# A change to a kernel

A Trainium2 kernel in raw Bass. Each change is traced through the code before it is run; then its result is given, and at the end why.

## The inputs

The reference program's inputs, by name, type and shape:

~~~text
x: float32 [6250, 128]
src: int32 [206250]
dst: int32 [206250]
edge_attr_128: float32 [206250, 128]
edge_attr_64: float32 [206250, 64]
L0_gnn_W1: float32 [3, 128, 128]
L0_gnn_b1: float32 [3, 128]
L0_gnn_g_mlp: float32 [3, 128]
L0_gnn_be_mlp: float32 [3, 128]
L0_gnn_W2: float32 [3, 128, 128]
L0_gnn_b2: float32 [3, 128]
L0_gnn_g_out: float32 [3, 128]
L0_gnn_be_out: float32 [3, 128]
L1_gnn_W_proj_w: float32 [128, 192]
L1_gnn_W_proj_b: float32 [128]
L1_gnn_attn_vec: float32 [4, 32]
L1_gnn_W_out_w: float32 [128, 128]
L1_gnn_W_out_b: float32 [128]
L1_gnn_ln_gamma: float32 [128]
L1_gnn_ln_beta: float32 [128]
~~~

## The kernel

This version passes the check below. Parts that the changes do not touch are left out, as marked.

~~~python
import numpy as np
import concourse.bass as bass
from concourse import mybir
from contextlib import ExitStack
F32 = mybir.dt.float32
I32 = mybir.dt.int32
ALU = mybir.AluOpType
ACT = mybir.ActivationFunctionType
AX = mybir.AxisListType
P = 128
EPS = 1e-5
BIG = 1.0e38
class Link:
    def __init__(self, engine, sem, start=0):
        self.engine, self.sem, self.start, self.n = engine, sem, start, 0
    def step(self, instruction):
        instruction.then_inc(self.sem, 1)
        self.n += 1
        self.engine.wait_ge(self.sem, self.start + self.n)
def gnn_program(nc, x, src, dst, ea128, ea64, W1, b1, g_mlp, be_mlp, W2, b2, g_out, be_out,
                Wproj, bproj, attn, Wout, bout, gamma, beta, out):
    N, D = x.shape
# ... lines 23 to 25 left out
    H, HD = attn.shape
    assert D == P and H * HD == P and EF * 2 == P
    J = 8
    GE = J * P
    G = -(-E // GE)
    assert G % 2 == 0
# ... lines 32 to 34 left out
    assert RP > 0
    EP = G * GE
    NOWHERE = -1000000
    WIN = 64
# ... lines 39 to 44 left out
    NB = 4
    SF = EP // P
    SLAST = E - (P - 1) * SF
    assert 0 < SLAST
    DH = D + H
    AW = max(NP + WIN, SF * H, NT * DH)
    K = 4
    B = G // K
    R = G % K
    assert B >= 3 and R > 0 and R % 2 == 0
    RING = 3
    NW = -(-NP // WIN)
    UN = max(d for d in range(1, 9) if NT % d == 0)
# ... lines 58 to 70 left out
    with ctx:
# ... lines 72 to 79 left out
        ring = sb("ring", [P, max(2 * NP, RING * K * GE)])
# ... lines 81 to 92 left out
        lgc = sb("lgc", [P, RING, K * J * H])
        exc = sb("exc", [P, RING, K * J * H])
# ... lines 95 to 97 left out
        ident = sb("ident", [P, P])
# ... lines 99 to 132 left out
        assert AW + 2 * SF + 3 <= max(2 * NP, RING * K * GE)
        dedge = ring[:, AW:AW + SF + 2].bitcast(I32)
        cap = ring[:, AW + SF + 2:AW + 2 * SF + 3]
        lgs = sb("lgs", [P, K * J, H])
        mxs = sb("mxs", [P, K * J, H])
        caps = sb("caps", [P, K * J + 1])
        capf = sb("capf", [H, 1])
        pair = sb("pair", [P, 2, H])
        rows = sb("rows", [H, 2, P])
        carry = sb("carry", [H, P + 2])
        carried = sb("carried", [P, H])
        mlast = sb("mlast", [H, 1])
        top = sb("top", [H, 1])
        fac = sb("fac", [H, 1])
        facp = sb("facp", [P, 1])
# ... lines 148 to 154 left out
        wps = [pb(f"wps{i}", [P, 512]) for i in range(2)]
# ... lines 156 to 164 left out
        def load_edges(sp, tile, t, g, s_done, s_rest, rest):
            F = t.shape[1]
            if isinstance(g, int) and g == G - 1:
# ... lines 168 to 186 left out
        def layer_norm(v, link, s_v, s_a, s_n, src3, dst3):
            with v.Fori(0, NT // UN) as b:
                for u in range(UN):
                    last = nc.vector.bn_stats(lnst[:, bass.ds(b * UN + u, 1), :].rearrange("p t s -> p (t s)"),
                                              src3[:, bass.ds(b * UN + u, 1), :].rearrange("p t d -> p (t d)"))
            link.step(v.drain())
            me, ve, mo, vo = (lnst[:, :, i] for i in (1, 2, 4, 5))
            link.step(nc.vector.tensor_tensor(dif[:, :], me, mo, ALU.subtract))
            link.step(nc.vector.tensor_tensor(dif[:, :], dif[:, :], dif[:, :], ALU.mult))
            link.step(nc.vector.tensor_tensor(var[:, :], ve, vo, ALU.add))
            link.step(nc.vector.tensor_scalar(var[:, :], var[:, :], 1.0 / D, EPS, ALU.mult, ALU.add))
            nc.vector.scalar_tensor_tensor(var[:, :], dif[:, :], 0.25, var[:, :], ALU.mult, ALU.add).then_inc(s_v, 1)
            link.step(nc.vector.tensor_tensor(nmr[:, :], me, mo, ALU.add))
            v.wait_ge(s_a, 1)
            link.step(nc.vector.reciprocal(var[:, :], var[:, :]))
            link.step(nc.vector.scalar_tensor_tensor(nmr[:, :], nmr[:, :], -0.5, var[:, :], ALU.mult, ALU.mult))
# ... lines 203 to 209 left out
        def flag_on(engine):
            return engine.value_load(flagi[0:1, 0:1], min_val=0, max_val=1)
# ... lines 212 to 224 left out
        with nc.Block() as block:
            @block.sync
            def _(sp):
# ... lines 228 to 233 left out
                for tab, arr in ((srci, src), (dsti, dst)):
                    sp.dma_start(tab[:, 0:(G - 1) * J].rearrange("p (g j) -> p g j", j=J),
                                 arr[0:(G - 1) * GE].rearrange("(g p j) -> p g j", p=P, j=J)).then_inc(s_ld, 16)
                    last = tab[:, (G - 1) * J:G * J]
                    sp.dma_start(last[0:RP, :], arr[(G - 1) * GE:(G - 1) * GE + RP * J
                                                    ].rearrange("(p j) -> p j", j=J)).then_inc(s_ld, 16)
                    if RJ:
                        sp.dma_start(last[RP:RP + 1, 0:RJ], arr[E - RJ:E].unsqueeze(0)).then_inc(s_ld, 16)
# ... lines 242 to 289 left out
            def _(v):
                link = Link(v, s_l0)
                v.wait_ge(s_io, 12)
                nc.vector.tensor_scalar(ident[:, :], rampi[:, :], 0.0, None, ALU.is_equal).then_inc(s_c0, 1)
# ... lines 294 to 297 left out
                link.step(nc.vector.memset(we2[:, :, :], 0.0))
                v.wait_ge(s_x, 16 * ROWS)
                layer_norm(v, link, s_v0, s_a0, s_nt0, xres[:, :, :], bN)
                assert link.n == LN0 + 1
                v.wait_ge(s_ld, 16 * LOADS)
                link.step(nc.vector.tensor_copy(dloc[:, :], dsti[:, :]))
                nc.vector.tensor_copy(dmiss[:, :], dsti[:, :])
                v.wait_ge(s_t0, CH + 1)
                link.step(nc.vector.tensor_tensor(
                    dloc[:, :].rearrange("p (g j) -> p g j", j=J), dloc[:, :].rearrange("p (g j) -> p g j", j=J),
                    wps[0][:, 0:G].unsqueeze(2).to_broadcast([P, G, J]), ALU.subtract))
                inside = cap[:, 0:G * J]
                link.step(nc.vector.tensor_scalar(inside, dloc[:, :], 0.0, None, ALU.is_ge))
                link.step(nc.vector.scalar_tensor_tensor(inside, dloc[:, :], float(WIN), inside, ALU.is_lt, ALU.mult))
                link.step(nc.vector.scalar_tensor_tensor(dmiss[:, :], inside, float(NOWHERE), dmiss[:, :],
                                                         ALU.mult, ALU.add))
                link.step(nc.vector.tensor_scalar(inside, dmiss[:, :], 0.0, None, ALU.is_ge))
                link.step(nc.vector.tensor_reduce(bad[:, 0:1], inside, AX.X, ALU.add))
                v.wait_ge(s_de, 16 * 5)
                link.step(nc.vector.tensor_tensor(cap[:, :], dedge[:, 1:SF + 2], dedge[:, 0:SF + 1], ALU.is_lt))
                link.step(nc.vector.memset(cap[0:1, 0:1], 0.0))
                link.step(nc.vector.tensor_reduce(bad[:, 1:2], cap[:, :], AX.X, ALU.add))
                nc.vector.tensor_tensor(bad[:, 0:1], bad[:, 0:1], bad[:, 1:2], ALU.add).then_inc(s_c0, 1)
                v.wait_ge(s_t0, CH + 3)
                nc.vector.tensor_scalar(flagi[:, :], wps[0][0:1, 511:512], 1.0, None, ALU.min)
                nc.vector.tensor_copy(pcols[:, :], wps[1][:, 0:6 * L])
# ... lines 324 to 341 left out
            def _(pe):
                pe.wait_ge(s_c0, 1)
                for c, (o, w) in enumerate(chunks):
# ... lines 345 to 347 left out
                    for t in range(w // P):
                        last = nc.tensor.transpose(nps[:, c % NB, t * P:(t + 1) * P], bN[:, o // P + t, :],
                                                   ident[:, :])
                    last.then_inc(s_t0, 1)
# ... lines 352 to 354 left out
                nc.tensor.matmul(wps[0][:, 0:G], ones[0:1, :], firsts, start=True, stop=True).then_inc(s_t0, 1)
                pe.wait_ge(s_ld, 16 * LOADS)
                nc.tensor.transpose(wps[1][:, 0:6 * L], params[:, :], ident[0:6 * L, 0:6 * L])
                nc.tensor.transpose(tps[0][:, 0:P], wp[:, 0:D], ident[:, :])
                nc.tensor.transpose(tps[0][:, P:2 * P], wp[:, D:D + 2 * EF], ident[:, :])
                nc.tensor.transpose(tps[0][:, 2 * P:3 * P], wo[:, :], ident[:, :])
                nc.tensor.transpose(tps[1][:, 0:H], selh[:, :], ident[0:H, 0:H]).then_inc(s_t0, 1)
                pe.wait_ge(s_c0, 2)
                nc.tensor.matmul(wps[0][0:1, 511:512], bad[:, 0:1], onec[:, :], start=True, stop=True).then_inc(s_t0, 1)
# ... lines 364 to 391 left out
        g_idx, g_row, g_edge, g_msg, g_relu = (sem(f"g_{x}") for x in ("idx", "row", "edge", "msg", "relu"))
# ... lines 393 to 395 left out
        LINKS = 8
        def general_window(v, q, w, s_hot_, s_win_, s_acc_, sums, credit=0):
# ... lines 398 to 401 left out
            for sums_, product, n in sums:
# ... lines 403 to 406 left out
        with nc.Block() as block:
            @block.sync
            def _(sp):
# ... lines 410 to 413 left out
                with sp.Fori(0, L) as l:
# ... lines 415 to 429 left out
                    sp.nop(nofuse=True)
                    with sp.If(flag > 0):
                        sp.wait_ge(s_acc[1], (l + 1) * PAIRS + 1)
                        sp.nop(nofuse=True)
# ... lines 434 to 438 left out
                    sp.nop(nofuse=True)
# ... lines 440 to 442 left out
            def _(p):
                flag = flag_on(p)
                with p.Fori(0, L) as l:
                    p.wait_ge(s_tab, (l + 1) * (ROWS * 16))
                    p.nop(nofuse=True)
                    with p.Fori(0, PAIRS) as k:
                        for s in range(2):
                            p.wait_ge(s_idx[s], l * PAIRS + k + 1)
                            p.nop(nofuse=True)
# ... lines 452 to 456 left out
                    with p.If(flag > 0):
                        with p.Fori(0, G) as g:
                            p.wait_ge(g_idx, l * G + g + 1)
                            p.nop(nofuse=True)
# ... lines 461 to 464 left out
                    p.nop(nofuse=True)
            @block.vector
            def _(v):
# ... lines 468 to 477 left out
                nc.vector.tensor_scalar(cap[:, :], cap[:, :], -2.0 * BIG, BIG, ALU.mult, ALU.add).then_inc(s_cap, 1)
                with v.Fori(0, L) as l:
                    link = Link(v, s_l1, l * LINKS)
                    v.wait_ge(s_bv, l * 6 + 1)
                    v.nop(nofuse=True)
# ... lines 483 to 488 left out
                    with v.Fori(0, PAIRS) as k:
                        for s in range(2):
# ... lines 491 to 510 left out
                            nc.vector.tensor_tensor(acc[:, bass.ds(first, WIN)], wps[s][:, 0:WIN],
                                                    acc[:, bass.ds(first, WIN)], ALU.add).then_inc(s_acc[s], 1)
                    v.nop(nofuse=True)
                    with v.If(flag > 0):
                        with v.Fori(0, G) as g:
# ... lines 516 to 525 left out
                            with v.Fori(0, NW) as w:
                                q = m * NW + w
                                general_window(v, q, w, g_hot, g_win, g_acc, [(acc, wps[0], P)])
                    v.nop(nofuse=True)
                    for half in range(2):
                        for c, (o, w) in enumerate(chunks):
                            if half == 0:
                                v.wait_ge(s_z1e, l * CH + c + 1)
                                last = nc.vector.bn_stats(stats[:, c, :], zbuf[:, o:o + real[c]])
                            else:
# ... lines 536 to 539 left out
                                last = nc.vector.bn_stats(stats[:, c, :], acc[:, o:o + real[c]])
                        link.step(last)
                        v.nop(nofuse=True)
                        link.step(nc.vector.bn_aggr(mv[:, :], stats[:, :, :].rearrange("p c s -> p (c s)")))
                        nc.vector.tensor_scalar(std[:, :], mv[:, 1:2], EPS, None, ALU.add).then_inc(s_bv, 1)
                        v.wait_ge(s_ba, l * 2 + half + 1)
                        link.step(nc.vector.reciprocal(std[:, :], std[:, :]))
# ... lines 547 to 549 left out
                        link.step(nc.vector.scalar_tensor_tensor(shf[:, :], mv[:, 0:1], -1.0, scl[:, :],
# ... lines 551 to 553 left out
                    assert link.n == LINKS
# ... lines 555 to 579 left out
            def _(pe):
# ... lines 581 to 584 left out
                with pe.Fori(0, L) as l:
                    for c, (o, w) in enumerate(chunks):
# ... lines 587 to 589 left out
                        for t in range(w // P):
                            last = nc.tensor.transpose(nps[:, c % NB, t * P:(t + 1) * P],
                                                       acc[:, o + t * P:o + (t + 1) * P], ident[:, :])
                        last.then_inc(s_tp, 1)
                    with pe.Fori(0, PAIRS) as k:
                        for s in range(2):
# ... lines 596 to 599 left out
                            for j in range(J):
                                last = nc.tensor.matmul(wps[s][:, 0:WIN], msg[:, s, j * D:(j + 1) * D],
                                                        hot[:, s, j, :], start=(j == 0), stop=(j == J - 1))
                            last.then_inc(s_win[s], 1)
                    for s in range(2):
                        pe.wait_ge(s_acc[s], (l + 1) * PAIRS + 1)
                    pe.nop(nofuse=True)
                    with pe.If(flag > 0):
                        with pe.Fori(0, G) as g:
                            pe.wait_ge(g_relu, l * G + g + 1)
                            pe.nop(nofuse=True)
                            with pe.Fori(0, NW) as w:
                                pe.wait_ge(g_hot, (l * G + g) * NW + w + 1)
                                for j in range(J):
                                    last = nc.tensor.matmul(wps[0][:, 0:WIN], msg[:, 0, j * D:(j + 1) * D],
                                                            hot[:, 0, j, :], start=(j == 0), stop=(j == J - 1))
                                last.then_inc(g_win, 1)
                        pe.wait_ge(g_acc, (l + 1) * (G * NW))
                        pe.nop(nofuse=True)
# ... lines 619 to 645 left out
        with nc.Block() as block:
# ... lines 647 to 656 left out
            def project2(pe, c):
# ... lines 658 to 661 left out
                for t in range(w // P):
# ... lines 663 to 666 left out
                    nc.tensor.matmul(wps[c % 2][:, t * H:(t + 1) * H], acc[:, o + t * P:o + (t + 1) * P],
                                     wna[:, :], start=True, stop=False)
                    last = nc.tensor.matmul(wps[c % 2][:, t * H:(t + 1) * H], ones[:, :], bpa[:, :],
                                            start=False, stop=True)
                last.then_inc(s_p2, 1)
            @block.tensor
            def _(pe):
                for c, (o, w) in enumerate(chunks):
# ... lines 675 to 677 left out
                    for t in range(w // P):
                        last = nc.tensor.transpose(nps[:, c % NB, t * P:(t + 1) * P],
                                                   acc[:, o + t * P:o + (t + 1) * P], ident[:, :])
                    last.then_inc(s_t2, 1)
                pe.wait_ge(s_r2, CH)
                for c, (o, w) in enumerate(chunks):
# ... lines 684 to 686 left out
                    for t in range(w // P):
                        last = nc.tensor.transpose(nps[:, c % 2, t * P:(t + 1) * P], bN[:, o // P + t, :],
                                                   ident[:, :])
                    last.then_inc(s_u2, 1)
# ... lines 691 to 694 left out
            def _(v):
                link = Link(v, s_l2)
                for c, (o, w) in enumerate(chunks):
                    v.wait_ge(s_t2, c + 1)
                    nc.vector.tensor_tensor(xres[:, o // P:(o + w) // P, :],
                                            nps[:, c % NB, 0:w].rearrange("p (t d) -> p t d", d=D),
                                            xres[:, o // P:(o + w) // P, :], ALU.add).then_inc(s_r2, 1)
                v.wait_ge(s_r2, CH)
                layer_norm(v, link, s_v2, s_a2, s_n2, xres[:, :, :], bN)
                for c, (o, w) in enumerate(chunks):
                    v.wait_ge(s_p2, c + 1)
                    t0, t1 = o // P, (o + w) // P
                    nc.vector.tensor_copy(zX[:, t0:t1, D:DH], wps[c % 2][:, 0:(t1 - t0) * H].rearrange(
                        "p (t h) -> p t h", h=H))
                    nc.vector.tensor_copy(zX[:, t0:t1, 0:D], nps[:, 2 + c % 2, 0:w].rearrange(
                        "p (t d) -> p t d", d=D)).then_inc(s_q2, 1)
            @block.sync
            def _(sp):
                sp.wait_ge(s_r2, CH)
                sp.dma_start(xres_d[:, :], xres[:, :, :].rearrange("p t d -> p (t d)")).then_inc(s_d2, 16)
                for c in range(CH):
                    sp.wait_ge(s_q2, c + 1)
                    for t, k, n, rows_ in node_rows(table2, c):
                        sp.dma_start(rows_, zX[0:n, t:t + k, :]).then_inc(s_d2, 16)
                sp.wait_ge(s_d2, 16 * (ROWS + 1))
        s_ef = [sem(f"s_ef{i}") for i in range(K)]
        s_ft = [sem(f"s_ft{i}") for i in range(2)]
        s_fs = [sem(f"s_fs{i}") for i in range(2)]
        s_pe = [sem(f"s_pe{i}") for i in range(2)]
        s_xp = [sem(f"s_xp{i}") for i in range(2)]
        s_id3 = [sem(f"s_id3{i}") for i in range(2)]
        s_g3 = [sem(f"s_g3{i}") for i in range(2)]
        s_keep = sem("s_keep")
        s_rest3 = sem("s_rest3")
        s_lgd = sem("s_lgd")
        s_lgs = sem("s_lgs")
        s_sub = sem("s_sub")
        s_exp = sem("s_exp")
        s_exd = sem("s_exd")
        s_exc = sem("s_exc")
        s_sr = sem("s_sr")
        s_sc = sem("s_sc")
        s_sl = sem("s_sl")
        s_fp = sem("s_fp")
        s_fc = sem("s_fc")
        s_f3 = sem("s_f3")
        s_h3 = [sem(f"s_h3{i}") for i in range(2)]
        s_m3 = [sem(f"s_m3{i}") for i in range(2)]
        s_w3 = [sem(f"s_w3{i}") for i in range(2)]
        s_a3 = [sem(f"s_a3{i}") for i in range(2)]
        s_z3 = sem("s_z3")
        num = zbuf
        den = xden[0:H, :]
        gx3 = gx[:, :, :].rearrange("p s (j c) -> p s j c", c=DH)
# ... lines 749 to 773 stand in the diff
                for i in range(RING):
                    iteration(k * RING + 3 + i, i)
            for b in range(3 + LOOPS * RING, B + 3):
                iteration(b, b % RING)
        with nc.Block() as block:
            @block.sync
            def _(sp):
                flag = flag_on(sp)
                def features(b, q):
                    slot = ea[:, :, :].rearrange("p s e -> p (s e)")[:, q * J * EF:(q + 1) * J * EF]
# ... lines 784 to 790 stand in the diff
                    sp.dma_start(lg_d[bass.ds(b * (K * GE), n * GE), :].rearrange("(q p j) h -> p q (j h)", p=P, j=J),
                                 lgc[:, m, 0:n * J * H].rearrange("p (q c) -> p q c", q=n)).then_inc(s_lgd, 16)
                    sp.nop(nofuse=True)
                    with sp.If(flag > 0):
                        sp.dma_start(xp_d[bass.ds(b * (K * P), n * P), :].rearrange("(q p) c -> p q c", p=P),
                                     ring_rows(m, 0, n).rearrange("p (q c) -> p q c", q=n)).then_inc(s_keep, 16)
                        sp.wait_ge(s_keep, (b + 1) * 16)
                        sp.nop(nofuse=True)
                    sp.nop(nofuse=True)
                    f = n * J
                    sp.dma_start(caps[:, 0:f], cap_d[bass.ds(b * (K * GE), n * GE)].rearrange("(p f) -> p f", f=f)
                                 ).then_inc(s_lgs, 16)
                    with nc.allow_non_contiguous_dma(reason="one word of each partition"):
                        sp.dma_start(caps[:, f:f + 1], cap_d[bass.ds(b * (K * GE) + 1, n * GE)].rearrange(
                            "(p f) -> p f", f=f)[:, f - 1:f]).then_inc(s_lgs, 16)
                    sp.dma_start(capf[:, :], cap_d[bass.ds(b * (K * GE), 1)].partition_broadcast(H)
                                 ).then_inc(s_lgs, 16)
                    sp.wait_ge(s_lgd, (b + 1) * 16)
# ... lines 809 to 823 stand in the diff
                    for i in range(RING):
# ... lines 825 to 831 stand in the diff
                with p.Fori(0, PAIRS) as k:
                    for s in range(2):
                        p.wait_ge(s_id3[s], k + 1)
                        p.nop(nofuse=True)
                        for j in range(J):
                            nc.gpsimd.indirect_dma_start(
                                gx[:, s, j * DH:(j + 1) * DH], None, table2,
                                bass.IndirectOffsetOnAxis(ap=idx[:, s, j:j + 1], axis=0)).then_inc(s_g3[s], 16)
            @block.tensor
            def _(pe):
                for s in range(2):
                    pe.sem_inc(s_pe[s], 1)
                    pe.sem_inc(s_w3[s], 1)
                def rows_step(b, m, q):
                    s, n = q % 2, count(b, q)
                    pe.wait_ge(s_ef[q], (b + 1) * 16)
                    pe.wait_ge(s_xp[s], n + 1)
                    for t in range(J // 2):
                        last = nc.tensor.transpose(
                            tps[s][:, t * P:(t + 1) * P],
                            ea[:, :, :].rearrange("p s e -> p (s e)")[:, q * J * EF + t * P:q * J * EF + (t + 1) * P],
                            ident[:, :])
                    last.then_inc(s_ft[s], 1)
                    pe.wait_ge(s_fs[s], n + 1)
                    for t in range(J // 2):
                        nc.tensor.matmul(nps[:, 2 * s + t // 2, (t % 2) * 2 * D:(t % 2 + 1) * 2 * D],
                                         eft[:, s, t * P:(t + 1) * P], we2[:, :, :].rearrange("p a d -> p (a d)"),
                                         start=True, stop=True)
                        last = nc.tensor.matmul(tps[s][:, 2 * t * H:2 * (t + 1) * H],
# ... lines 861 to 875 stand in the diff
                        nc.tensor.matmul(wps[0][:, FACP:FACP + 1], selh[:, :], fac[:, :],
                                         start=True, stop=True).then_inc(s_fp, 1)
                def sum_step(b, m, q):
                    s, n = q % 2, count(b, q)
                    pe.wait_ge(s_h3[s], n + 1)
                    pe.wait_ge(s_m3[s], n + 1)
                    pe.wait_ge(s_a3[s], n + 1)
                    for j in range(J):
                        nc.tensor.matmul(wps[s][:, 0:WIN], msg[:, s, j * D:(j + 1) * D], hot[:, s, j, :],
                                         start=(j == 0), stop=(j == J - 1))
                    for j in range(J):
                        last = nc.tensor.matmul(wps[s][0:H, DENS:DENS + WIN],
# ... lines 888 to 894 stand in the diff
                for s in range(2):
                    v.sem_inc(s_xp[s], 1)
                    v.sem_inc(s_a3[s], 1)
                for s in range(2):
                    nc.vector.tensor_copy(idx[:, s, :], srci[:, s * J:(s + 1) * J]).then_inc(s_id3[s], 1)
                nc.vector.memset(num[:, 0:NP + WIN], 0.0)
                nc.vector.memset(mlast[:, :], -BIG)
                nc.vector.memset(carry[:, :], -BIG)
                nc.vector.memset(den, 0.0).then_inc(s_z3, 1)
                v.wait_ge(s_z3, 1)
                def rows_step(b, m, q):
                    s, n = q % 2, count(b, q)
                    v.wait_ge(s_pe[s], n + 2)
                    v.wait_ge(s_g3[s], (n + 1) * (16 * J))
                    nc.vector.tensor_tensor(ring_rows(m, q).rearrange("p (j d) -> p j d", d=D),
                                            nps[:, 2 * s:2 * s + 2, :].rearrange("p b (j d) -> p (b j) d", d=D),
                                            gx3[:, s, :, 0:D], ALU.add)
                    nc.vector.tensor_tensor(
                        lgc[:, m, q * J * H:(q + 1) * J * H].rearrange("p (j h) -> p j h", h=H),
                        tps[s][:, 0:J * H].rearrange("p (j h) -> p j h", h=H),
# ... lines 915 to 927 stand in the diff
                        for h in range(H):
                            i, o = data[:, 0:f, h], mxs[:, 0:f, h]
# ... lines 930 to 966 stand in the diff
                    v.wait_ge(s_w3[s], n + 2)
                    v.wait_ge(s_a3[1 - s], n + s + 1)
                    nc.vector.tensor_tensor(num[:, bass.ds(first, WIN)], wps[s][:, 0:WIN],
                                            num[:, bass.ds(first, WIN)], ALU.add)
                    nc.vector.tensor_tensor(den[:, bass.ds(first, WIN)], wps[s][0:H, DENS:DENS + WIN],
                                            den[:, bass.ds(first, WIN)], ALU.add).then_inc(s_a3[s], 1)
# ... lines 973 to 981 stand in the diff
                        dloc[:, bass.ds((b * K + q) * J, J)].unsqueeze(2).to_broadcast([P, J, WIN]),
                        ALU.is_equal).then_inc(s_h3[s], 1)
                    v.wait_ge(s_exc, (b + 1) * 16)
                    nc.vector.tensor_tensor(
                        msg[:, s, :].rearrange("p (q d) -> p q d", d=HD),
# ... lines 987 to 1005 stand in the diff
                def rows_step(b, m, q):
                    s, n = q % 2, count(b, q)
# ... lines 1008 to 1015 stand in the diff
                        a.wait_ge(s_sub, b * 2 + 2)
                        nc.scalar.activation(mxs[:, 0:f, :], mxs[:, 0:f, :], ACT.Exp).then_inc(s_exp, 1)
# ... lines 1018 to 1024 stand in the diff
        m_step = sem("m_step")
        m_node = sem("m_node")
        m_idx = sem("m_idx")
        m_row = sem("m_row")
        m_out = sem("m_out")
        STEPS = 6
        nodemax = rec[:, :].rearrange("p (t h) -> p t h", h=H)
        with nc.Block() as block:
            @block.sync
            def _(sp):
                flag = flag_on(sp)
                with sp.If(flag > 0):
                    with sp.Fori(0, E // CB) as c:
                        sp.wait_ge(m_free, c + 1)
                        sp.dma_start(ea[:, 0, 0:CB].bitcast(I32),
                                     dst[bass.ds(c * CB, CB)].partition_broadcast(P)).then_inc(m_load, 16)
                        sp.dma_start(ea[:, 1, 0:CB * H],
                                     lg_d[bass.ds(c * CB, CB), :].rearrange("f h -> (f h)").partition_broadcast(P)
                                     ).then_inc(m_load, 16)
                    sp.wait_ge(m_free, E // CB + 1)
                    sp.dma_start(nm_d.rearrange("(t p) h -> p t h", p=P), nodemax).then_inc(m_node, 16)
                    sp.wait_ge(m_node, 16)
                    sp.nop(nofuse=True)
                    with sp.Fori(0, G) as g:
                        sp.wait_ge(m_row, (g + 1) * (16 * J))
                        sp.dma_start(by_group(mx_d, g), lg[:, :, :].rearrange("p j h -> p (j h)")
                                     ).then_inc(m_out, 16)
                    sp.wait_ge(m_out, G * 16)
                sp.nop(nofuse=True)
            @block.gpsimd
            def _(p):
                flag = flag_on(p)
                with p.If(flag > 0):
                    p.wait_ge(m_node, 16)
                    p.nop(nofuse=True)
                    with p.Fori(0, G) as g:
                        p.wait_ge(m_idx, g + 1)
                        p.nop(nofuse=True)
                        for j in range(J):
                            nc.gpsimd.indirect_dma_start(
                                lg[:, j, :], None, nm_d,
                                bass.IndirectOffsetOnAxis(ap=idg[:, j:j + 1], axis=0)).then_inc(m_row, 16)
                p.nop(nofuse=True)
            @block.vector
            def _(v):
                flag = flag_on(v)
                with v.If(flag > 0):
                    v.sem_inc(m_free, 1)
                    nc.vector.memset(rec[:, :], -BIG)
                    with v.Fori(0, E // CB) as c:
                        v.wait_ge(m_load, (c + 1) * 32)
                        nc.vector.tensor_copy(gx[:, 0, 0:CB], ea[:, 0, 0:CB].bitcast(I32)).then_inc(m_cast, 1)
                        v.wait_ge(m_cast, c + 1)
                        v.nop(nofuse=True)
                        with v.Fori(0, NT) as t:
                            n = [(c * NT + t) * STEPS]
                            def step(i):
                                i.then_inc(m_step, 1)
                                n[0] = n[0] + 1
                                v.wait_ge(m_step, n[0])
                            step(nc.vector.tensor_scalar(gx[:, 0, CB:2 * CB], gx[:, 0, 0:CB], nodeid[:, 0:1],
                                                         2.0 * BIG, ALU.is_equal, ALU.mult))
                            step(nc.vector.tensor_scalar(gx[:, 0, CB:2 * CB], gx[:, 0, CB:2 * CB], BIG, None,
                                                         ALU.subtract))
                            step(nc.vector.tensor_tensor(
# ... lines 1090 to 1092 left out
                            step(nc.vector.tensor_reduce(blockmax[:, :], gx[:, 1, 0:CB * H].rearrange(
                                "p (h f) -> p h f", h=H), AX.X, ALU.max))
                            step(nc.vector.tensor_tensor(rec[:, bass.ds(t * H, H)], rec[:, bass.ds(t * H, H)],
                                                         blockmax[:, :], ALU.max))
                            step(nc.vector.tensor_scalar(gx[:, 0, 0:CB], gx[:, 0, 0:CB], float(P), None,
# ... lines 1098 to 1104 left out
                v.nop(nofuse=True)
# ... lines 1106 to 1112 left out
        with nc.Block() as block:
            @block.sync
            def _(sp):
# ... lines 1116 to 1122 left out
                sp.nop(nofuse=True)
            @block.vector
            def _(v):
# ... lines 1126 to 1132 left out
                v.nop(nofuse=True)
            @block.scalar
            def _(a):
# ... lines 1136 to 1139 left out
                a.nop(nofuse=True)
        h_load, h_msg, h_hot, h_win, h_acc, h_zero = (
            sem(f"h_{x}") for x in ("load", "msg", "hot", "win", "acc", "zero"))
        with nc.Block() as block:
            @block.sync
            def _(sp):
# ... lines 1146 to 1152 left out
                sp.nop(nofuse=True)
            @block.vector
            def _(v):
                flag = flag_on(v)
                with v.If(flag > 0):
# ... lines 1158 to 1161 left out
                    v.nop(nofuse=True)
                    with v.Fori(0, G) as g:
# ... lines 1164 to 1171 left out
                        v.nop(nofuse=True)
                        with v.Fori(0, NW) as w:
                            general_window(v, g * NW + w, w, h_hot, h_win, h_acc,
                                           [(num, wps[0], P), (den, tps[0], H)], credit=1)
                v.nop(nofuse=True)
            @block.tensor
            def _(pe):
                flag = flag_on(pe)
                with pe.If(flag > 0):
                    with pe.Fori(0, G) as g:
                        pe.wait_ge(h_msg, (g + 1) * 2)
                        pe.nop(nofuse=True)
                        with pe.Fori(0, NW) as w:
                            pe.wait_ge(h_hot, g * NW + w + 1)
                            for j in range(J):
                                nc.tensor.matmul(wps[0][:, 0:WIN], msg[:, 0, j * D:(j + 1) * D], hot[:, 0, j, :],
                                                 start=(j == 0), stop=(j == J - 1))
                            for j in range(J):
                                last = nc.tensor.matmul(tps[0][0:H, 0:WIN], lg[:, j, :], hot[:, 0, j, :],
                                                        start=(j == 0), stop=(j == J - 1))
                            last.then_inc(h_win, 1)
                pe.nop(nofuse=True)
# ... lines 1194 to 1212 left out
        with nc.Block() as block:
            def project(pe, c):
# ... lines 1215 to 1218 left out
                for t in range(w // P):
                    nc.tensor.matmul(wps[c % 2][:, t * P:(t + 1) * P], num[:, o + t * P:o + (t + 1) * P],
                                     woT[:, :], start=True, stop=False)
                    last = nc.tensor.matmul(wps[c % 2][:, t * P:(t + 1) * P], ones[:, :], bo[:, :],
                                            start=False, stop=True)
                last.then_inc(s_p6, 1)
# ... lines 1225 to 1232 left out
            def _(pe):
                for t in range(NT):
                    last = nc.tensor.transpose(tps[0][:, t * H:(t + 1) * H], den[0:H, t * P:(t + 1) * P],
                                               ident[0:H, 0:H])
                last.then_inc(s_k6, 1)
                pe.wait_ge(s_q6, 2)
                for c, (o, w) in enumerate(chunks):
                    if c >= 2:
                        pe.wait_ge(s_i6, c - 1)
                    for t in range(w // P):
                        last = nc.tensor.transpose(nps[0:H, c % 2, t * P:(t + 1) * P],
                                                   rec[:, (o // P + t) * H:(o // P + t + 1) * H], ident[:, :])
                    last.then_inc(s_j6, 1)
# ... lines 1246 to 1259 left out
            def _(v):
                link = Link(v, s_l6)
# ... lines 1262 to 1273 left out
                layer_norm(v, link, s_y6, s_a6, s_n6, aN, bN)
# ... lines 1275 to 1285 left out
            def _(a):
                def rows6(c):
                    o, w = chunks[c]
                    a.wait_ge(s_p6, c + 1)
                    nc.scalar.activation(acc[:, o:o + w], wps[c % 2][:, 0:w], ACT.Relu).then_inc(s_h6, 1)
# ... lines 1291 to 1325 left out
~~~

## The check

Each version is built for the chip and then run in the instruction-level simulator with its race detector on. The run must end, and the outputs must be finite and agree with the reference within bounds. A version can fail by a data race, a semaphore race, a deadlock, NaN or inf, wrong values, a read of memory that it has not written, or a refusal by the build. The simulator fills memory that was never written with NaN and refuses most reads of bytes that still belong to an earlier tile.

## Change 1, to the kernel above

~~~diff
--- before.py
+++ after.py
@@ -749,25 +749,33 @@
         LINKS3 = 12
         DENS, TURN, FACP = WIN, 2 * WIN, 2 * WIN + 2 * P
         assert RING == 3
-        LOOPS = (B - 3) // RING
+        LOOPS = (B - 4) // RING
         def groups_of(b):
             return R if isinstance(b, int) and b == B else K
         def count(b, q):
             return b * (K // 2) + q // 2
         def ring_rows(m, q, n=1):
             return ring[:, (m * K + q) * GE:(m * K + q + n) * GE]
-        def by_chunks(engine, rows, turn, sums, ahead):
+        def by_chunks(engine, rows, between, sums, after, ahead):
             def iteration(b, m):
                 edge = isinstance(b, int)
                 for q in range(K):
-                    if not (edge and b > B) and q < groups_of(b):
-                        rows(b, m, q)
-                    if ahead and 1 <= q <= 2 and not (edge and (b < 1 or b > B + 1)):
-                        turn(b - 1, (m - 1) % RING, q - 1)
+                    if not ahead:
+                        if not (edge and b > B) and q < groups_of(b):
+                            rows(b, m, q)
+                    elif q + 1 < groups_of(b) and not (edge and b > B):
+                        rows(b, m, q + 1)
+                    elif q + 1 == K and not (edge and b >= B):
+                        rows(b + 1, (m + 1) % RING, 0)
+                    maxima = not (edge and (b < 1 or b > B + 1))
+                    if maxima:
+                        between(b - 1, q)
                     if not (edge and b < 2) and q < groups_of(b - 2 if edge else b):
                         sums(b - 2, (m - 2) % RING, q)
-                    if not ahead and q < 2 and not (edge and (b < 1 or b > B + 1)):
-                        turn(b - 1, (m - 1) % RING, q)
+                    if maxima:
+                        after(b - 1, q)
+            if ahead:
+                rows(0, 0, 0)
             for b in range(3):
                 iteration(b, b)
             with engine.Fori(0, LOOPS) as k:
@@ -784,7 +792,7 @@
                     if not (isinstance(b, int) and b == 0):
                         sp.wait_ge(s_ft[q % 2], count(b - 1, q) + 1)
                     load_edges(sp, slot, ea64, b * K + q, s_ef[q], s_rest3, 16)
-                def move(b, m):
+                def logits(b, m):
                     n = groups_of(b)
                     for s in range(2):
                         sp.wait_ge(s_xp[s], count(b, n) + 1)
@@ -809,15 +817,25 @@
                     sp.dma_start(lgs[:, 0:f, :].rearrange("p f h -> p (f h)"),
                                  lg_d[bass.ds(b * (K * GE), n * GE), :].rearrange("(p f) h -> p (f h)", f=f)
                                  ).then_inc(s_lgs, 16)
+                def exponentials(b, m):
+                    n = groups_of(b)
                     sp.wait_ge(s_exd, (b + 1) * 16)
                     sp.dma_start(exc[:, m, 0:n * J * H].rearrange("p (q c) -> p q c", q=n),
                                  ex_d[bass.ds(b * (K * GE), n * GE), :].rearrange("(q p j) h -> p q (j h)", p=P, j=J)
                                  ).then_inc(s_exc, 16)
                 def chunk(b, m):
-                    for q in range(groups_of(b)):
+                    edge = isinstance(b, int)
+                    for q in range(2, groups_of(b)):
                         features(b, q)
-                    if not (isinstance(b, int) and b == 0):
-                        move(b - 1, (m - 1) % RING)
+                    if not (edge and b == 0):
+                        logits(b - 1, (m - 1) % RING)
+                    if not (edge and b == B):
+                        for q in range(2):
+                            features(b + 1, q)
+                    if not (edge and b == 0):
+                        exponentials(b - 1, (m - 1) % RING)
+                features(0, 0)
+                features(0, 1)
                 for b in range(3):
                     chunk(b, b)
                 with sp.Fori(0, LOOPS) as k:
@@ -825,7 +843,8 @@
                         chunk(k * RING + 3 + i, i)
                 for b in range(3 + LOOPS * RING, B + 1):
                     chunk(b, b % RING)
-                move(B, B % RING)
+                logits(B, B % RING)
+                exponentials(B, B % RING)
                 sp.wait_ge(s_exc, (B + 1) * 16)
             @block.gpsimd
             def _(p):
@@ -861,15 +880,19 @@
                                                 eft[:, s, t * P:(t + 1) * P],
                                                 wea[:, :, :].rearrange("p a h -> p (a h)"), start=True, stop=True)
                     last.then_inc(s_pe[s], 1)
-                def turn_step(b, m, turn):
-                    pe.wait_ge(s_sr, b * 4 + 2 * turn + 1)
-                    o = TURN
-                    nc.tensor.transpose(wps[0][0:H, o:o + P], pair[:, 0, :], ident[:, :])
-                    nc.tensor.transpose(wps[0][0:H, o + P:o + 2 * P], pair[:, 1, :], ident[:, :]).then_inc(s_sc, 1)
-                    pe.wait_ge(s_sr, b * 4 + 2 * turn + 2)
-                    pe.nop(nofuse=True)
-                    c = 2 if turn == 1 else 0
-                    nc.tensor.transpose(wps[1][:, TURN:TURN + H], carry[:, c:c + P], ident[0:H, 0:H]).then_inc(s_sc, 1)
+                def after_step(b, q):
+                    if q < 2:
+                        pe.wait_ge(s_sr, b * 4 + 2 * q + 1)
+                        nc.tensor.transpose(wps[0][0:H, TURN:TURN + P], pair[:, 0, :], ident[:, :])
+                        nc.tensor.transpose(wps[0][0:H, TURN + P:TURN + 2 * P], pair[:, 1, :],
+                                            ident[:, :]).then_inc(s_sc, 1)
+                def between_step(b, q):
+                    turn = q - 1
+                    if turn in (0, 1):
+                        pe.wait_ge(s_sr, b * 4 + 2 * turn + 2)
+                        pe.nop(nofuse=True)
+                        nc.tensor.transpose(wps[turn][:, TURN:TURN + H], carry[:, 2 * turn:2 * turn + P],
+                                            ident[0:H, 0:H]).then_inc(s_sc, 1)
                     if turn == 1:
                         pe.wait_ge(s_exp, b * 2 + 1)
                         pe.nop(nofuse=True)
@@ -888,7 +911,7 @@
                                                 exc[:, m, (q * J + j) * H:(q * J + j + 1) * H], hot[:, s, j, :],
                                                 start=(j == 0), stop=(j == J - 1))
                     last.then_inc(s_w3[s], 1)
-                by_chunks(pe, rows_step, turn_step, sum_step, ahead=True)
+                by_chunks(pe, rows_step, between_step, sum_step, after_step, ahead=True)
             @block.vector
             def _(v):
                 link = [Link(v, s_sl)]
@@ -915,13 +938,8 @@
                         gx3[:, s, :, D:DH], ALU.add).then_inc(s_xp[s], 1)
                     v.wait_ge(s_xp[s], n + 2)
                     nc.vector.tensor_copy(idx[:, s, :], srci[:, bass.ds((b * K + q + 2) * J, J)]).then_inc(s_id3[s], 1)
-                def turn_step(b, m, turn):
+                def turn(b, back):
                     f = groups_of(b) * J
-                    back = turn == 1
-                    if not back:
-                        link[0] = Link(v, s_sl, b * LINKS3)
-                        v.wait_ge(s_lgs, (b + 1) * 64)
-                    step = link[0].step
                     cp = caps[:, 1:f + 1][:, ::-1] if back else caps[:, 0:f]
                     data = mxs if back else lgs
                     def scans(initial):
@@ -930,37 +948,58 @@
                             if back:
                                 i, o = i[:, ::-1], o[:, ::-1]
                             last = nc.vector.tensor_tensor_scan(o, cp, i, initial(h), ALU.min, ALU.max)
-                        step(last)
-                    scans(lambda h: -BIG)
+                        return last
+                    return f, cp, scans
+                def maxima_ends(b, back):
+                    f, cp, scans = turn(b, back)
+                    link[0].step(scans(lambda h: -BIG))
                     end = 0 if back else f - 1
                     nc.vector.tensor_copy(pair[:, 0, :], mxs[:, end, :])
-                    step(nc.vector.tensor_reduce(pair[:, 1, 0:1], cp, AX.X, ALU.min))
+                    link[0].step(nc.vector.tensor_reduce(pair[:, 1, 0:1], cp, AX.X, ALU.min))
                     nc.vector.tensor_copy(pair[:, 1, 1:H], pair[:, 1, 0:1].to_broadcast([P, H - 1])).then_inc(s_sr, 1)
-                    v.wait_ge(s_sc, b * 4 + 2 * turn + 1)
-                    o = TURN
+                def maxima_across(b, back):
+                    v.wait_ge(s_sc, b * 4 + 2 * back + 1)
                     if not back:
                         nc.vector.tensor_copy(carry[:, 0:1], mlast[:, :])
-                    step(nc.vector.tensor_copy(rows[:, :, :],
-                                               wps[0][0:H, o:o + 2 * P].rearrange("h (a p) -> h a p", a=2)))
+                    link[0].step(nc.vector.tensor_copy(rows[:, :, :], wps[0][0:H, TURN:TURN + 2 * P].rearrange(
+                        "h (a p) -> h a p", a=2)))
                     d0, d1, o = rows[:, 1, :], rows[:, 0, :], carry[:, 1:P + 1]
                     if back:
                         d0, d1, o = d0[:, ::-1], d1[:, ::-1], o[:, ::-1]
                     nc.vector.tensor_tensor_scan(o, d0, d1, -BIG if back else mlast[:, 0:1],
                                                  ALU.min, ALU.max).then_inc(s_sr, 1)
-                    v.wait_ge(s_sr, b * 4 + 2 * turn + 2)
+                    v.wait_ge(s_sr, b * 4 + 2 * back + 2)
                     if back:
-                        step(nc.vector.scalar_tensor_tensor(top[:, :], carry[:, 1:2], capf[:, 0:1], carry[:, 0:1],
-                                                            ALU.min, ALU.max))
+                        link[0].step(nc.vector.scalar_tensor_tensor(top[:, :], carry[:, 1:2], capf[:, 0:1],
+                                                                    carry[:, 0:1], ALU.min, ALU.max))
                         nc.vector.tensor_tensor(top[:, :], carry[:, 0:1], top[:, :], ALU.subtract).then_inc(s_sub, 1)
                     else:
-                        step(nc.vector.tensor_copy(mlast[:, :], carry[:, P:P + 1]))
-                    v.wait_ge(s_sc, b * 4 + 2 * turn + 2)
-                    step(nc.vector.tensor_copy(carried[:, :], wps[1][:, TURN:TURN + H]))
-                    scans(lambda h: carried[:, h:h + 1])
+                        link[0].step(nc.vector.tensor_copy(mlast[:, :], carry[:, P:P + 1]))
+                def maxima_within(b, back):
+                    f, cp, scans = turn(b, back)
+                    v.wait_ge(s_sc, b * 4 + 2 * back + 2)
+                    link[0].step(nc.vector.tensor_copy(carried[:, :], wps[int(back)][:, TURN:TURN + H]))
+                    link[0].step(scans(lambda h: carried[:, h:h + 1]))
                     if back:
                         nc.vector.tensor_tensor(mxs[:, 0:f, :], lgs[:, 0:f, :], mxs[:, 0:f, :],
                                                 ALU.subtract).then_inc(s_sub, 1)
-                        assert link[0].n == LINKS3, link[0].n
+                def between_step(b, q):
+                    if q in (1, 2):
+                        maxima_across(b, q == 2)
+                def after_step(b, q):
+                    if q == 0:
+                        link[0] = Link(v, s_sl, b * LINKS3)
+                        v.wait_ge(s_lgs, (b + 1) * 64)
+                        maxima_ends(b, False)
+                    if q == 1:
+                        maxima_within(b, False)
+                        maxima_ends(b, True)
+                    if q == 2:
+                        maxima_within(b, True)
+                        assert link[0].n == LINKS3
+                    if q == 3:
+                        v.wait_ge(s_fp, b + 1)
+                        nc.vector.tensor_copy(facp[:, :], wps[0][:, FACP:FACP + 1]).then_inc(s_fc, 1)
                 def add_window(b, q):
                     s, n = q % 2, count(b, q)
                     first = v.value_load(dsti[0:1, bass.ds((b * K + q) * J, 1)], min_val=0, max_val=N - 1)
@@ -973,9 +1012,6 @@
                 def sum_step(b, m, q):
                     s, n = q % 2, count(b, q)
                     start = isinstance(b, int) and b == 0
-                    if q == 2:
-                        v.wait_ge(s_fp, b + 2)
-                        nc.vector.tensor_copy(facp[:, :], wps[0][:, FACP:FACP + 1]).then_inc(s_fc, 1)
                     v.wait_ge(s_w3[s], n + 1)
                     nc.vector.tensor_tensor(
                         hot[:, s, :, :], win[:, :].unsqueeze(1).to_broadcast([P, J, WIN]),
@@ -987,19 +1023,21 @@
                         ring_rows(m, q).rearrange("p (q d) -> p q d", d=HD),
                         exc[:, m, q * J * H:(q + 1) * J * H].unsqueeze(2).to_broadcast([P, J * H, HD]),
                         ALU.mult).then_inc(s_m3[s], 1)
+                    if q in (1, 2):
+                        v.wait_ge(s_sc, (b + 1) * 4 + 2 * q)
                     if q > 0:
                         add_window(b, q - 1)
                     elif not start:
                         add_window(b - 1, K - 1)
                         first = v.value_load(dsti[0:1, bass.ds(b * (K * J), 1)], min_val=0, max_val=N - 1)
-                        v.wait_ge(s_fc, b)
+                        v.wait_ge(s_fc, b + 1)
                         v.wait_ge(s_a3[(K - 1) % 2], count(b - 1, K - 1) + 2)
                         nc.vector.tensor_tensor(num[:, bass.ds(first, 1)], num[:, bass.ds(first, 1)],
                                                 facp[:, 0:1], ALU.mult)
                         nc.vector.tensor_tensor(den[:, bass.ds(first, 1)], den[:, bass.ds(first, 1)],
                                                 fac[:, :], ALU.mult).then_inc(s_f3, 1)
                         v.wait_ge(s_f3, b)
-                by_chunks(v, rows_step, turn_step, sum_step, ahead=False)
+                by_chunks(v, rows_step, between_step, sum_step, after_step, ahead=False)
                 add_window(B, R - 1)
             @block.scalar
             def _(a):
@@ -1008,8 +1046,8 @@
                     a.wait_ge(s_ft[s], n + 1)
                     a.wait_ge(s_pe[s], n + 1)
                     nc.scalar.copy(eft[:, s, :], tps[s][:, :]).then_inc(s_fs[s], 1)
-                def turn_step(b, m, turn):
-                    if turn == 1:
+                def between_step(b, q):
+                    if q == 2:
                         f = groups_of(b) * J
                         a.wait_ge(s_sub, b * 2 + 1)
                         nc.scalar.activation(fac[:, :], top[:, :], ACT.Exp).then_inc(s_exp, 1)
@@ -1018,7 +1056,7 @@
                         a.wait_ge(s_exp, b * 2 + 2)
                         a.dma_start(ex_d[bass.ds(b * (K * GE), f * P), :].rearrange("(p f) h -> p (f h)", f=f),
                                     mxs[:, 0:f, :].rearrange("p f h -> p (f h)")).then_inc(s_exd, 16)
-                by_chunks(a, rows_step, turn_step, lambda b, m, q: None, ahead=True)
+                by_chunks(a, rows_step, between_step, lambda b, m, q: None, lambda b, q: None, ahead=True)
         m_free = sem("m_free")
         m_load = sem("m_load")
         m_cast = sem("m_cast")
~~~

### Trace

1. The diff, hunk by hunk.
- `LOOPS` becomes `(B - 4) // RING`. `by_chunks` takes `between` and `after`. With `ahead`, rows run one group early, and the order is rows, between, sums, after.
- Sync: `move` splits into `logits` and `exponentials`. Feature loads 0 and 1 move one chunk earlier (`ea` slots, `s_ef`, `s_ft`).
- Tensor: the pair transposes (`wps[0]` TURN) go to `after_step`. The carry transpose goes to `wps[turn]`, and FACP stays in `wps[0]` (`s_sc`, `s_sr`, `s_exp`, `s_fp`).
- Vector: the turn splits into ends, across and within. The facp copy moves to `after` q=3. `sum_step` gains a wait on `s_sc`, and its `s_fc` wait becomes `b + 1`.
- Scalar: the exponentials run at between q == 2.

2. Loop bounds. `R > 0`, `R % 2 == 0` and K = 4 give R = 2. Static iterations cover 0, 1, 2 and then 3 + LOOPS*3 to B+2. The last symbolic b is 3*LOOPS + 2, at most B-2. Do the lookahead calls `rows(b + 1, ...)` and `features(b + 1, q)` overrun? Symbolic b+1 reaches B-1 at most, a full chunk. At b = B-1, sync loads `features(B, 0)` and `features(B, 1)`, and at q=3 the tensor engine runs `rows(B, ..., 0)`. At b = B, q=0 gives `rows(B, m, 1)`. At q=1, `q + 1 < groups_of(b)` is 2 < 2, false, and the elif needs q = 3, where `b >= B` stops it. Chunk B has exactly its two groups.

3. Can the sync order form a cycle in a middle trip? `features(b + 1, 0)` waits `s_ft[0]` for `rows(b, 0)`, issued by the tensor engine in iteration b-1. `features(b + 1, 1)` needs `rows(b, 1)`, which stands at q=0 of iteration b, before `after_step(b-1, 0)`. `logits(b - 1)` needs only the vector rows of iteration b-1. `exponentials(b - 1)` follows and is needed by the sums of iteration b+1. No engine needs it sooner, so this order moves forward.

4. Next, `wps[0]` in iteration b, with c = b-1 the maxima chunk. Tensor at q=0: sums into `wps[0]`, then wait `s_sr` 4c+1, pair transposes, `s_sc` 4c+1. Vector at q=1: `maxima_across` waits 4c+1, reads TURN, and its scan posts `s_sr` 4c+2. Tensor at q=1 then writes the carry transpose and posts `s_sc` 4c+2.
Could the vector's `add_window(b-2, 0)` read `wps[0]` beside that write? Its call follows `v.wait_ge(s_sc, (b + 1) * 4 + 2 * q)`. The parameter b here is the sums chunk c-1, so the value is 4c+2, which orders it. The tensor's next `wps[0]` write waits `s_sr` 4c+3, posted by `maxima_ends(b, True)` after both vector reads.

5. Then q=2. The tensor engine waits `s_sr` 4c+4, transposes into `wps[1]`, posts `s_sc` 4c+4, and after `s_exp` 2c+1 writes FACP in `wps[0]`. The vector's `add_window(b-2, 1)` reads `wps[1]` only after the wait for 4c+4. `maxima_within(b, True)` reads `wps[1]` next. The tensor's q=3 window in `wps[1]` waits `s_h3[1]`, posted by a later vector instruction. FACP is read at q=3 after `s_fp` reaches c+1. The next `wps[0]` window needs a later `s_h3[0]`. Bank traffic is paired in the middle trips.

6. The rescale: `v.wait_ge(s_fc, b + 1)` for sums chunk b runs in iteration b+2. Facp copies for chunks 0..b finished being issued by iteration b+1, so b+1 increments exist. For sums chunk B, the copy of chunk B stands in iteration B+1, where `maxima` is still true. The count B+1 is reached.

7. The same end question for the new `s_sc` wait. Its value assumes that a maxima chunk runs beside the sums: maxima chunk b+1 for sums chunk b. First use, iteration 2, sums chunk 0: it waits 6 and 8, while maxima chunk 1 posts 5 to 8. Good. Iteration B+1, sums chunk B-1: it waits 4B+2 and 4B+4, while maxima chunk B posts 4B+1 to 4B+4. Good.
Iteration B+2, sums chunk B: `maxima = not (edge and (b < 1 or b > B + 1))` is False, so neither `between` nor `after` is called on any engine. Yet `sums` is called with q=0 and q=1, since `q < groups_of(b - 2 ...)` is q < 2.

8. In that call q=1 meets `if q in (1, 2): v.wait_ge(s_sc, (b + 1) * 4 + 2 * q)` with b = B: it waits for 4(B+1)+2. Who increments `s_sc`? In `after_step`, one for q=0 and one for q=1. In `between_step`, one for turn 0 and one for turn 1. That makes four per chunk, chunks 0 to B, 4(B+1) in all. The openings of the tensor and vector blocks pre-increment `s_pe`, `s_w3`, `s_xp` and `s_a3`, never `s_sc`. With B = 3, for example, the total is 16 and the wait asks for 18. The condition on q does not exclude the last chunk.

9. Does anything later on the tensor queue raise it? Its last work is `sum_step(B, m, 1)`, which posts `s_w3[1]` only. The vector has already posted `s_h3[1]` and `s_m3[1]`, so the tensor engine finishes. The vector never reaches `add_window(B, 0)` or `add_window(B, R - 1)`, and the block cannot close.

10. Remaining places. `lgs` is reloaded by `logits(b)` after `exponentials(b - 1)` waited on `s_exd`, hence after the subtract that read it. `fac` of chunk c is rewritten after `s_sub` 2c+1, which the vector posts after the q=0 rescale that used the old value. `carry[:, 2 * turn:2 * turn + P]` spans columns 2 to P+1 for turn 1; the old code used the same slice. No earlier fault appears in these.

11. Weighing: the middle trips look ordered, and no race was found ahead of the end. The missing two increments are independent of schedule and of the data flag. The forecast is a hang of the vector engine in iteration B+2, at the `s_sc` wait for sums chunk B, q=1.

Verdict before the run: it deadlocks (chance of passing: 3 in 100).

### Result

The version deadlocked.

~~~text
DeadlockException: Deadlock detected!
simulate(): machine quiescent with 5 timeline(s) still parked — deadlock:
  The program has branches, so an instruction said to be still to come may never run.
  Core 0: DVE is stuck at I-6392 (TensorLoad, kernel.py:1005): s_sc (Sem192) is 204 and must be >= 206. Everything found on this core that adds to it has run; PE I-4284 (Matmult, kernel.py:894) is the last in program order.
  Core 0: PL is stuck at I-6666 (EventSemaphore, just before kernel.py:211): barrier_Pool_Activation_PE_DVE_SP_gather (Sem96) is 3 and must be >= 4. DVE I-6661 (Drain, just before kernel.py:211) would add 1, but comes 17 instructions after I-6392, where DVE is stuck; 16 more instructions would add to it.
  Core 0: SP is stuck at I-6664 (EventSemaphore, just before kernel.py:211): barrier_Pool_Activation_PE_DVE_SP_release (Sem97) is 0 and must be >= 1. PL I-6667 (EventSemaphore, just before kernel.py:211) would add 4, but comes 1 instruction after I-6666, where PL is stuck; 4 more instructions would add to it.
  Core 0: PE is stuck at I-6660 (EventSemaphore, just after kernel.py:910): barrier_Pool_Activation_PE_DVE_SP_release (Sem97) is 0 and must be >= 1. PL I-6667 (EventSemaphore, just before kernel.py:211) would add 4, but comes 1 instruction after I-6666, where PL is stuck; 4 more instructions would add to it.
  ... the rest is left out
~~~

## Trying a fix

Step 8 found this fault: DVE's `s_sc` stands at 204, which is 4(B+1) with B = 50, and must reach 206, which is 4(B+1)+2, with PE I-4284 the last adder. The last sums chunk has no maxima beside it, so the wait must skip it.

~~~diff
--- before.py
+++ after.py
@@ -1024,5 +1024,5 @@
                         exc[:, m, q * J * H:(q + 1) * J * H].unsqueeze(2).to_broadcast([P, J * H, HD]),
                         ALU.mult).then_inc(s_m3[s], 1)
-                    if q in (1, 2):
+                    if q in (1, 2) and not (isinstance(b, int) and b == B):
                         v.wait_ge(s_sc, (b + 1) * 4 + 2 * q)
                     if q > 0:
~~~

Sums chunk B is reached only with a static b, so the new test drops exactly the wait that nothing can satisfy. No carry transpose runs in iteration B+2: `add_window(B, 0)` reads `wps[0]` after `s_w3[0]`, while the tensor engine's last window is in `wps[1]`. All other waits stay. The remaining risk is a fault in the final blocks or in the values that the deadlock hid; it looks small. Chance of passing: 92 in 100.

The patched version passed the check.

The run confirms that the skipped wait was all that held the simulated program back, and that the final blocks and the values hid no further fault; it was not run on a chip. The patch cures the fault and gives up nothing: of the added waits only the one at sums chunk B, q = 1, goes, and the waits for chunks 0 to B-1 stay. For the B = 50 of this run no other printed place needs mending. For B = 3, which `assert B >= 3` still allows, the new `LOOPS` is -1 and the patch does not mend that.

## Why change 1 failed

The deciding rule, from the code and the message, is that a wait must not ask for more than all the increments that can reach it. Before the change the vector's `s_sc` waits stood inside `turn_step`, which `by_chunks` called only for chunks 0 to B, so each wait came with its own increments. A chip would hang too; the Trainium skill's page on debugging hangs lists unsatisfiable semaphore waits as a cause.

The trace in hindsight. Steps 7 and 8 decided it. The run confirms step 9 as well: PE finished its work and stands at the barrier. Recounted: the last symbolic b is at most B-2, sums chunk 0 waits for 6 and 8, and sums chunk B-1 waits for 4B+2 and 4B+4. One example is false: step 8's B = 3. There `LOOPS = (B - 4) // RING` is -1, so `range(3 + LOOPS * RING, B + 3)` would start again at 0 and overlap the first three iterations, and the total of 16 does not stand. Step 2 gives the bounds of the static iterations rightly but misses that at B = 3 `LOOPS` is -1. The general count stands for the B = 50 of this run. The result settles the doubt about a further increment, since the message says that everything found that adds to `s_sc` has run. The patched version passed, so the bank orderings of steps 4 and 5 raised no objection in the simulator; that proves nothing about a chip.

To carry over. When a software pipeline gains a wait in one stage on a semaphore that a neighbouring stage raises for the next chunk, compare the last trip's wait value with the total of all increments, because the neighbouring stage may already have ended.
